# A change to a kernel

A Trainium2 kernel in Tile. Each change is traced through the code before it is run; then its result is given, and at the end why.

## The inputs

From the reference program:

~~~python
kernel_name = 'mk_perceiver_d2_seqx_r4_6a7776'
~~~

The reference program's inputs, by name, type and shape:

~~~text
x: float32 [16, 64, 256]
ctx_1024: float32 [16, 1024, 256]
L0_xattn_Wq: float32 [256, 16, 64]
L0_xattn_bq: float32 [16, 64]
L0_xattn_Wk: float32 [256, 16, 64]
L0_xattn_bk: float32 [16, 64]
L0_xattn_Wv: float32 [256, 16, 64]
L0_xattn_bv: float32 [16, 64]
L0_xattn_Wo: float32 [16, 64, 256]
L0_xattn_bo: float32 [256]
L0_attn_wq: float32 [256, 64]
L0_attn_bq: float32 [64]
L0_attn_wqc: float32 [64, 128]
L0_attn_bqc: float32 [128]
L0_attn_wqr: float32 [256, 128]
L0_attn_bqr: float32 [128]
L0_attn_wkv: float32 [256, 64]
L0_attn_bkv: float32 [64]
L0_attn_wkr: float32 [256, 128]
L0_attn_bkr: float32 [128]
L0_attn_wkc: float32 [64, 128]
L0_attn_bkc: float32 [128]
L0_attn_wv: float32 [64, 256]
L0_attn_bv: float32 [256]
L0_attn_wo: float32 [256, 256]
L0_attn_bo: float32 [256]
L0_ffn_theta: float32 [256, 256]
L0_ffn_phi: float32 [256, 256]
L0_ffn_theta_noise: float32 [256, 256]
L0_ffn_phi_noise: float32 [256, 256]
L1_xattn_gamma_x: float32 [256]
L1_xattn_beta_x: float32 [256]
L1_xattn_gamma_l: float32 [256]
L1_xattn_beta_l: float32 [256]
L1_xattn_Wq: float32 [256, 512]
L1_xattn_Wkv: float32 [256, 1024]
L1_xattn_Wo: float32 [512, 256]
L1_attn_Wq: float32 [256, 1024]
L1_attn_Wk: float32 [256, 1024]
L1_attn_Wv: float32 [256, 1024]
L1_attn_Wpost: float32 [1024, 256]
L1_ffn_Wr: float32 [256, 8]
L1_ffn_W1: float32 [8, 256, 1024]
L1_ffn_W2: float32 [8, 1024, 256]
~~~

## The kernel

This version passes the check below. Parts that the changes do not touch are left out, as marked.

~~~python
from contextlib import ExitStack
import concourse.bass as bass
import concourse.tile as tile
from concourse import mybir
from concourse.masks import make_identity
from concourse._compat import with_exitstack
F32 = mybir.dt.float32
AF = mybir.ActivationFunctionType
ALU = mybir.AluOpType
AX = mybir.AxisListType
P = 128
B, M, D = 16, 64, 256
NTOK = B * M
NT = NTOK // P
NC = D // P
N = 1024
NKT = N // P
EPS = 1e-5
MASKED = -3.0e38
TWO_PI = 6.283185307179586
# ... lines 21 to 28 stand in the diff
NROWB = 2048
A_WQ, A_WKV, A_WQR, A_WQRS, A_WKR, A_WKRS = 0, 64, 128, 256, 384, 512
K2_COS, K2_SIN, K2_CAUSAL, K2_HEAD, K2_HALF = 0, 64, 128, 192, 200
NK2 = 456
K6_TRI, K6_IOTA, K6_COL, K6_DESC, K6_SEL = 0, 128, 256, 257, 265
NK6 = 1289
@with_exitstack
def kernel_body(
    ctx: ExitStack,
    tc: tile.TileContext,
    x: bass.AP,
    context: bass.AP,
    cols_in: bass.AP,
    rows_in: bass.AP,
# ... lines 43 to 49 stand in the diff
    x_wv: bass.AP,
    x_wo: bass.AP,
    a_w1: bass.AP,
    a_w2: bass.AP,
    a_wo: bass.AP,
    f_w: bass.AP,
    l_wq: bass.AP,
    l_wkv: bass.AP,
    l_wo: bass.AP,
    s_wq: bass.AP,
    s_wk: bass.AP,
    s_wv: bass.AP,
    s_wo: bass.AP,
    m_wr: bass.AP,
    m_w1: bass.AP,
    m_w2: bass.AP,
    out: bass.AP,
):
    nc = tc.nc
    glob = ctx.enter_context(tc.tile_pool(name="glob", bufs=1))
    small = ctx.enter_context(tc.tile_pool(name="small", bufs=4))
    ps = ctx.enter_context(tc.tile_pool(name="ps", bufs=3, space=bass.MemoryType.PSUM))
    xs = glob.tile([P, NT, D], F32, tag="xs", name="xs")
    ident = glob.tile([P, P], F32, tag="ident", name="ident")
# ... lines 74 to 79 stand in the diff
        if n % 2:
            nc.scalar.copy(dst, src)
        else:
            nc.vector.tensor_copy(dst, src)
    def load_weight(pool, w, name):
        t = pool.tile([P, w.shape[0] // P, w.shape[1]], F32, tag="w", name=name)
        nc.gpsimd.dma_start(out=t, in_=w.rearrange("(c p) n -> p c n", p=P))
        return t
    def inverse_std(dst, var):
        nc.scalar.activation(dst, var, AF.Sqrt, bias=eps, scale=1.0)
        nc.vector.reciprocal(dst, dst)
    def layer_norm(pool, src, dst, key, n=NT):
        st = pool.tile([P, n, 6], F32, tag="ln_st", name=f"st_{key}")
        mv = pool.tile([P, n, 2], F32, tag="ln_mv", name=f"mv_{key}")
        rstd = pool.tile([P, n], F32, tag="ln_rstd", name=f"rstd_{key}")
        for t in range(n):
            nc.vector.bn_stats(st[:, t, :], src[:, t, :])
            nc.vector.bn_aggr(mv[:, t, :], st[:, t, :])
        inverse_std(rstd, mv[:, :, 1])
        for t in range(n):
            nc.vector.tensor_scalar(
                dst[:, t, :], src[:, t, :], mv[:, t, 0:1], rstd[:, t : t + 1],
                ALU.subtract, ALU.mult,
            )
    def turn_tile(pool, xn, key, gain=None, shift=None):
        hT = pool.tile([P, NC, P], F32, tag="hT", name=f"hT_{key}")
        pt = bank([P, NC, P], f"lnT_{key}")
        for c in range(NC):
            nc.tensor.transpose(pt[:, c, :], xn[:, 0, c * P : (c + 1) * P], ident)
        if gain is None:
            nc.vector.tensor_copy(hT, pt)
        else:
            for c in range(NC):
                nc.scalar.activation(
                    hT[:, c, :], pt[:, c, :], AF.Identity,
                    bias=cols[:, shift + c : shift + c + 1],
                    scale=cols[:, gain + c : gain + c + 1],
                )
        return hT
    def project_tile(dst, w, w0, m, hT):
        for c in range(NC):
            nc.tensor.matmul(
                dst, lhsT=w[:, c, w0 : w0 + m], rhs=hT[:, c, :],
                start=(c == 0), stop=(c == NC - 1),
            )
    def soft_exp(pool, s, n, key):
        nmax = small.tile([P, 1], F32, tag="nmax", name=f"nmax_{key}")
        nc.vector.tensor_reduce(nmax, s, AX.X, ALU.max, negate=True)
        pr = pool.tile([P, n], F32, tag="pr", name=f"pr_{key}")
        total = small.tile([P, 1], F32, tag="total", name=f"total_{key}")
        nc.scalar.activation(pr, s, AF.Exp, bias=nmax, scale=1.0, accum_out=total)
        return pr, total
    def soft_norm(pr, total, key):
# ... lines 133 to 156 stand in the diff
    make_identity(nc, ident)
    nc.gpsimd.memset(eps, EPS)
    wq1 = load_weight(wpool, x_wq, "wq1")
    ctx_tiles = {0: load_ctx(0)}
    wkT1 = load_weight(wpool, x_wk, "wkT1")
    nc.sync.dma_start(out=xs[:, 1:, :], in_=x3[:, 1:, :])
    rows = side.tile([P, NROW], F32, tag="rows", name="rows")
    k2 = side.tile([P, NK2], F32, tag="k2", name="k2")
# ... lines 165 to 171 left out
    def norm_x(t):
        xn_x[t] = x_h.tile([P, 1, D], F32, tag="xn_x", name=f"xn_x_{t}")
        layer_norm(x_h, xs[:, t : t + 1, :], xn_x[t], f"x_{t}", 1)
    norm_x(0)
    hT_x[0] = turn_tile(x_h, xn_x.pop(0), "x_0")
    with tc.tile_pool(name="x_start", bufs=1) as sp:
        rowsb = sp.tile([P, NROWB], F32, tag="rowsb", name="rowsb")
        nc.gpsimd.dma_start(out=rowsb, in_=rowsb_in.broadcast_to([P, NROWB]))
        wv1 = load_weight(wpool, x_wv, "wv1")
        ctx_tiles[1] = load_ctx(1)
        wo1 = load_weight(wpool, x_wo, "wo1")
        nc.gpsimd.dma_start(out=rows, in_=rows_in.broadcast_to([P, NROW]))
# ... lines 184 to 191 left out
        nc.gpsimd.tensor_tensor(
            prod, wq1, bk_row.unsqueeze(1).broadcast_to([P, NC, 1024]), ALU.mult
        )
        nc.vector.tensor_reduce(wqb, prod.rearrange("p c (h e) -> p c h e", e=64), AX.X, ALU.add)
        prod2 = sp.tile([P, 1024], F32, tag="prod2", name="x_prod2")
        nc.gpsimd.tensor_tensor(prod2, rowsb[:, R_XBQ : R_XBQ + 1024], bk_row, ALU.mult)
        nc.vector.tensor_reduce(bqk, prod2.rearrange("p (h e) -> p h e", e=64), AX.X, ALU.add)
        nc.vector.tensor_scalar(wqb, wqb, 0.125, None, ALU.mult)
        nc.vector.tensor_scalar(bqk, bqk, 0.125, None, ALU.mult)
        turns = sp.tile([P, NC, 2, D], F32, tag="turns", name="f_turns")
        for k in range(2):
            nc.gpsimd.tensor_tensor(
                wcs[:, :, k, :], fw[:, :, 2 * k, :], fw[:, :, 2 * k + 1, :], ALU.add
# ... lines 205 to 210 left out
        for part in (6.28125, 1.9350051879882812e-03, 3.0199160617950838e-07):
# ... lines 212 to 224 left out
    def small_stages(t):
        v = {}
        def norm(key):
            v["xn"] = a_one.tile([P, 1, D], F32, tag="xn", name=f"xn_{key}_{t}")
            layer_norm(a_one, xs[:, t : t + 1, :], v["xn"], f"{key}_{t}", 1)
        def turn(key):
            v["hT"] = turn_tile(a_one, v["xn"], f"{key}_{t}")
        def project():
            hT = v["hT"]
# ... lines 234 to 247 left out
            qT = a_one.tile([P, 2, P], F32, tag="qT", name=f"a_qT_{t}")
            kT = a_one.tile([P, 2, P], F32, tag="kT", name=f"a_kT_{t}")
# ... lines 250 to 286 left out
            v["oT"] = a_one.tile([P, 2, P], F32, tag="oT", name=f"a_oT_{t}")
# ... lines 288 to 299 left out
            pr = a_two.tile([P, 8, 64], F32, tag="pr", name=f"a_pr_{t}_{g}")
# ... lines 301 to 319 left out
            v["pT", g] = a_one.tile([P, 4, P], F32, tag="pT", name=f"a_pT_{t}_{g}")
# ... lines 321 to 369 left out
    st = ExitStack()
    two = st.enter_context(tc.tile_pool(name="x_two", bufs=2))
    one = st.enter_context(tc.tile_pool(name="x_one", bufs=1))
    ps_s = st.enter_context(tc.tile_pool(name="x_ps_s", bufs=2, space=bass.MemoryType.PSUM))
    ps_o = st.enter_context(tc.tile_pool(name="x_ps_o", bufs=1, space=bass.MemoryType.PSUM))
    NPAIR = 8
    NSTEP = B * NPAIR
    PER_TILE = 2 * NPAIR
    ctxT, qT, qk, kb, pT, acc, pct, oT, probs = {}, {}, {}, {}, {}, {}, {}, {}, {}
    def queries(t, g):
        if g == 0:
            qT[t] = one.tile([P, NPAIR, P], F32, tag="qT", name=f"x_qT_{t}")
        pq = bank([P, 4, P], f"x_pq_{t}_{g}")
        for j in range(4):
            i = 4 * g + j
            for c in range(NC):
                nc.tensor.matmul(
                    pq[:, j, :], lhsT=wq1[:, c, i * P : (i + 1) * P],
                    rhs=hT_x[t][:, c, :],
                    start=(c == 0), stop=(c == NC - 1),
                )
        for j in range(4):
            i = 4 * g + j
            nc.vector.tensor_scalar(
                qT[t][:, i, :], pq[:, j, :], cols[:, C_XBQ + i : C_XBQ + i + 1], 0.125,
                ALU.add, ALU.mult,
            )
    def key_bias(t):
        kb[t] = two.tile([P, 2, NPAIR], F32, tag="kb", name=f"x_kb_{t}")
        pb = bank([P, NPAIR, 2], f"x_pb_{t}")
# ... lines 400 to 436 left out
        pt = bank([P, 4, P], f"ctxT_{b}_{g}")
# ... lines 438 to 444 left out
    def scores(s):
        b, i = divmod(s, NPAIR)
        t, u = divmod(b, 2)
        sc = ps_s.tile([P, N], F32, tag="s", name=f"x_s_{s}")
        for n in range(2):
            for c in range(NC):
                nc.tensor.matmul(
                    sc[:, n * 512 : (n + 1) * 512],
                    lhsT=qk[t][:, c, u, 2 * i : 2 * i + 2, :].rearrange("p h q -> p (h q)"),
                    rhs=ctxT[b][:, c, n * 512 : (n + 1) * 512],
                    start=(c == 0), stop=(c == NC - 1),
                )
        nmax = small.tile([P, 1], F32, tag="nmax", name=f"nmax_x_{s}")
        nc.vector.tensor_reduce(nmax, sc, AX.X, ALU.max, negate=True)
        add = kb[t][:, u, i : i + 1]
        shift = small.tile([P, 1], F32, tag="shift", name=f"shift_x_{s}")
        nc.vector.scalar_tensor_tensor(shift, nmax, add, add, ALU.subtract, ALU.add)
        pr = two.tile([P, N], F32, tag="pr", name=f"pr_x_{s}")
        total = small.tile([P, 1], F32, tag="total", name=f"total_x_{s}")
        nc.scalar.activation(pr, sc, AF.Exp, bias=shift, scale=1.0, accum_out=total)
        probs[s] = pr, total
    def turn_probs(s):
        pr, total = probs.pop(s)
        soft_norm(pr, total, f"x_{s}")
        w, j = divmod(s, 2)
        if j == 0:
            pT[w] = two.tile([P, NKT, 2, P], F32, tag="pT", name=f"x_pT_{w}")
        for h in range(2):
            pt = bank([P, 4, P], f"x_pt_{s}_{h}")
            for k in range(4):
                kk = 4 * h + k
                nc.tensor.transpose(pt[:, k, :], pr[:, kk * P : (kk + 1) * P], ident)
            copy(h, pT[w][:, 4 * h : 4 * h + 4, j, :], pt)
    def gather(w, c):
        b, j = divmod(w, NPAIR // 2)
        t, u = divmod(b, 2)
        if u == 0 and j == 0 and c == 0:
            pct[t] = one.tile([P, NC, 16, P], F32, tag="pct", name=f"x_pct_{t}")
        if c == 0:
            acc[w] = ps_o.tile([P, NC, 4, M], F32, tag="o", name=f"x_po_{w}")
        for k in range(NKT):
            nc.tensor.matmul(
                acc[w][:, c], lhsT=ctx_tiles[b][k // 4][:, k % 4, c * P : (c + 1) * P],
                rhs=pT[w][:, k], start=(k == 0), stop=(k == NKT - 1),
            )
        if c == NC - 1:
            nc.scalar.copy(
                pct[t][:, :, 4 * j : 4 * j + 4, u * M : (u + 1) * M], acc.pop(w)
            )
            del pT[w]
    def values(t, g):
        if g == 0:
            oT[t] = one.tile([P, NPAIR, P], F32, tag="oT", name=f"x_oT_{t}")
        pv = bank([P, 4, P], f"x_pv_{t}_{g}")
        for j in range(4):
            i = 4 * g + j
            for c in range(NC):
                for h in range(2):
                    e0 = i * P + 64 * h
                    nc.tensor.matmul(
                        pv[64 * h : 64 * h + 64, j, :], lhsT=wv1[:, c, e0 : e0 + 64],
                        rhs=pct[t][:, c, 2 * i + h, :],
                        start=(c == 0), stop=(c == NC - 1),
                    )
        bv = cols[:, C_XBV + 4 * g : C_XBV + 4 * g + 4]
        nc.vector.tensor_tensor(
            oT[t][:, 4 * g : 4 * g + 4, :], pv, bv.unsqueeze(2).broadcast_to([P, 4, P]), ALU.add
        )
    def output(t):
        po = bank([P, D], f"x_out_{t}")
        for i in range(NPAIR):
            nc.tensor.matmul(
                po, lhsT=oT[t][:, i, :], rhs=wo1[:, i, :],
                start=(i == 0), stop=(i == NPAIR - 1),
            )
        nc.vector.tensor_tensor(xs[:, t, :], po, xs[:, t, :], ALU.add)
        nc.gpsimd.tensor_tensor(
            xs[:, t, :], xs[:, t, :], rows[:, R_XBO : R_XBO + D], ALU.add
        )
    for g in range(2):
        queries(0, g)
    for g in range(4):
        turn_context(0, g)
    for g in range(4):
        absorb(0, g)
    key_bias(0)
    scores(0)
    pieces = []
    for s in range(NSTEP):
        b, i = divmod(s, NPAIR)
# ... lines 535 to 540 stand in the diff
        if s >= 2:
            gather((s - 2) // 2, s % 2)
        if b + 1 < B and i % 2 == 0:
            turn_context(b + 1, i // 2)
        if t and at in (2, 3):
            values(t - 1, at - 2)
        if t and at == 4:
            output(t - 1)
            pieces = small_stages(t - 1)
        elif pieces:
            pieces.pop(0)()
        if t + 1 < NT:
            if at == 5:
                norm_x(t + 1)
                hT_x[t + 1] = turn_tile(x_h, xn_x.pop(t + 1), f"x_{t + 1}")
            elif at in (7, 8):
                queries(t + 1, at - 7)
            elif at == 9:
                key_bias(t + 1)
            elif 10 <= at < 14:
                absorb(t + 1, at - 10)
    assert not pieces
    for c in range(NC):
        gather(NSTEP // 2 - 1, c)
    for g in range(2):
        values(NT - 1, g)
    output(NT - 1)
    pieces = small_stages(NT - 1)
    st.close()
    stx.close()
# ... lines 571 to 627 stand in the diff
            if hh >= NHALF:
                return
            if g == 0:
                cnT[hh] = two.tile([P, NC, 512], F32, tag="cnT", name=f"l_cnT_{hh}")
            pt = bank([P, NC, 2, P], f"l_pt_{qq}")
# ... lines 633 to 643 stand in the diff
                return
            b, n = divmod(hh, 2)
            at = slice(n * 512, (n + 1) * 512)
            for i in (2 * g, 2 * g + 1):
                kr2 = kT[b, i, n] = kp.tile([P, 512], F32, tag="kT", name=f"l_kT_{b}_{i}_{n}")
                pk = bank([P, 512], f"l_pk_{kk}_{i}")
                for c in range(NC):
                    nc.tensor.matmul(
                        pk, lhsT=wkv4[:, c, i * P : (i + 1) * P], rhs=cnT[hh][:, c, :],
# ... lines 653 to 659 stand in the diff
                    nc.sync.dma_start(
                        out=ks[32 * r : 32 * r + 32, :], in_=kr[32 * o : 32 * o + 32, :]
                    )
# ... lines 663 to 769 stand in the diff
                nc.tensor.matmul(
                    po, lhsT=oT[t][:, i, :], rhs=wo4[:, i, :],
                    start=(i == 0), stop=(i == NPAIR - 1),
                )
            nc.vector.tensor_tensor(xs[:, t, :], po, xs[:, t, :], ALU.add)
# ... lines 775 to 789 stand in the diff
            issue_one()
            keys(kk)
            if kk % 2 == 0:
# ... lines 793 to 805 stand in the diff
                gather((s - 2) // 2, s % 2)
            turn_context(s + 6)
            keys(s + 5)
            issue_one()
            if t and at == 2:
# ... lines 811 to 828 stand in the diff
    wo5 = load_weight(wpool, s_wo, "wo5")
    hT = stw.enter_context(tc.tile_pool(name="hT", bufs=1)).tile([P, NC, NTOK], F32, tag="hT", name="hT")
    def transpose_tokens(src, key):
        for n in range(2):
            for c in range(NC):
                pt = bank([P, 4, P], f"lnT_{key}_{n}_{c}")
                for k in range(4):
                    nc.tensor.transpose(
                        pt[:, k, :], src[:, 4 * n + k, c * P : (c + 1) * P], ident
                    )
                copy(c, hT[:, c, n * 512 : (n + 1) * 512], pt.rearrange("p k t -> p (k t)"))
    def project(dst, w, w0, m, rhs_n):
        for c in range(NC):
            nc.tensor.matmul(
                dst, lhsT=w[:, c, w0 : w0 + m], rhs=hT[:, c, rhs_n * 512 : (rhs_n + 1) * 512],
                start=(c == 0), stop=(c == NC - 1),
            )
    with ExitStack() as st:
        one = st.enter_context(tc.tile_pool(name="s_one", bufs=1))
        two = st.enter_context(tc.tile_pool(name="s_two", bufs=2))
        ps_s = st.enter_context(tc.tile_pool(name="s_ps_s", bufs=1, space=bass.MemoryType.PSUM))
        NPAIR = 8
        xn = one.tile([P, NT, D], F32, tag="xn", name="xn5")
        layer_norm(one, xs, xn, "s")
        transpose_tokens(xn, "s")
        qbd = one.tile([P, NPAIR, 8, P], F32, tag="qbd", name="s_qbd")
        nc.gpsimd.memset(qbd, 0.0)
        oT = one.tile([P, NPAIR, NTOK], F32, tag="oT", name="s_oT")
        scored = {}
        def projections(n):
            kT = one.tile([P, NPAIR, 512], F32, tag="kT", name=f"s_kT_{n}")
            v = one.tile([P, 4, 1024], F32, tag="v", name=f"s_v_{n}")
            for i in range(NPAIR):
                pq = bank([P, 512], f"s_pq_{n}_{i}")
                project(pq, wq5, i * P, P, n)
                for h in range(2):
                    r = slice(64 * h, 64 * h + 64)
                    copy(h, qbd[r, i, :, r], pq[r].rearrange("p (b q) -> p b q", q=M))
                pk = bank([P, 512], f"s_pk_{n}_{i}")
                project(pk, wk5, i * P, P, n)
                nc.vector.tensor_scalar(kT[:, i, :], pk, 0.125, None, ALU.mult)
            for k in range(4):
                t = 4 * n + k
                for j in range(2):
                    pv = bank([P, 512], f"s_pv_{n}_{k}_{j}")
                    for c in range(NC):
                        nc.tensor.matmul(
                            pv, lhsT=hT[:, c, t * P : (t + 1) * P],
# ... lines 877 to 881 left out
        def self_scores(t, kT):
            k = t % 4
            sc = ps_s.tile([P, 1536], F32, tag="s", name=f"s_s_{t}")
# ... lines 885 to 893 left out
            pr = two.tile([P, 16, M], F32, tag="pr", name=f"s_pr_{t}")
# ... lines 895 to 899 left out
        def self_attend(t, v):
            k = t % 4
            pr = scored.pop(t)
# ... lines 903 to 906 left out
            for g in range(2):
                pt = bank([P, 4, P], f"s_pt_{t}_{g}")
# ... lines 909 to 913 left out
                pT = two.tile([P, 4, P], F32, tag="pT", name=f"s_pT_{t}_{g}")
# ... lines 915 to 946 left out
    NE, FF = m_w1.shape[0], m_w1.shape[2]
# ... lines 948 to 952 left out
    with ExitStack() as st:
        one = st.enter_context(tc.tile_pool(name="m_one", bufs=1))
        two = st.enter_context(tc.tile_pool(name="m_two", bufs=2))
# ... lines 956 to 962 left out
        xn = one.tile([P, NT, D], F32, tag="xn", name="xn6")
# ... lines 964 to 991 left out
        pr = bank([P, NT, NE], "m_rank")
        nc.tensor.matmul(pr, lhsT=k6[:, K6_TRI : K6_TRI + P], rhs=flat, start=True, stop=True)
        pn = bank([P, NT, NE], "m_count")
        nc.tensor.matmul(pn, lhsT=ones, rhs=flat, start=True, stop=True)
        before = one.tile([P, NT, NE], F32, tag="before", name="m_before")
        slot = one.tile([P, NT, NE], F32, tag="slot", name="m_slot")
# ... lines 998 to 1030 left out
        for e in range(NE):
# ... lines 1032 to 1043 left out
            for n in range(2):
                pb = bank([P, 512], f"m_pb_{e}_{n}")
                nc.tensor.matmul(
                    pb, lhsT=k6[0:NE, K6_SEL + e * P : K6_SEL + (e + 1) * P],
# ... lines 1048 to 1073 left out
def _constants(np):
    f = np.float32
    def rope(length, dim):
        inv = f(1.0) / f(10000.0) ** (np.arange(0, dim, 2, dtype=f) / f(dim))
        freqs = np.arange(length, dtype=f)[:, None] * inv[None, :]
        emb = np.concatenate([freqs, freqs], axis=-1)
        sign = np.where(np.arange(dim) < dim // 2, f(-1.0), f(1.0))
        return np.cos(emb).astype(f), (np.sin(emb) * sign).astype(f)
    row, feat = np.arange(P), np.arange(D)
    k2 = np.zeros((P, NK2), f)
    cos, sin = rope(M, P)
    k2[:, K2_COS : K2_COS + 64] = cos.T
    k2[:, K2_SIN : K2_SIN + 64] = sin.T
    k2[:, K2_CAUSAL : K2_CAUSAL + 64] = np.where(
        np.arange(M)[None, :] <= row[:, None] % M, f(0.0), f(MASKED)
    )
    k2[:, K2_HEAD : K2_HEAD + 8] = row[:, None] // 16 == np.arange(8)[None, :]
    k2[:, K2_HALF : K2_HALF + D] = (feat[None, :] // 16) % 2 == row[:, None] // 64
    k4 = np.concatenate([np.concatenate([a.T, a.T], axis=0) for a in rope(N, 64)], axis=1)
    k6 = np.zeros((P, NK6), f)
# ... lines 1094 to 1096 left out
    k6[:, K6_DESC : K6_DESC + 8] = 8 - np.arange(8)
    for e in range(8):
        k6[e, K6_SEL + e * P : K6_SEL + (e + 1) * P] = 1.0
    return k2, np.ascontiguousarray(k4), k6
def _layout(np, a):
    def columns(v, n):
        v = np.reshape(v, (-1,))
        return v.reshape(n, -1).T
    def tall(v):
        c = np.zeros((P, 1), np.float32)
        c[: v.size, 0] = v
        return c
    def swapped(w):
        return np.concatenate([w[..., P // 2 :], w[..., : P // 2]], axis=-1)
    cols = np.concatenate(
        [
            columns(a["L0_xattn_bq"], 8),
            columns(a["L0_xattn_bv"], 8),
            tall(a["L0_attn_bq"]),
            tall(a["L0_attn_bkv"]),
            tall(a["L0_attn_bqc"]),
            tall(a["L0_attn_bkc"]),
            tall(a["L0_attn_bqr"]),
            tall(swapped(a["L0_attn_bqr"])),
            tall(a["L0_attn_bkr"]),
# ... lines 1122 to 1127 stand in the diff
    rows = np.concatenate(
        [
            a["L0_xattn_bo"],
            a["L0_attn_bv"],
            a["L0_attn_bo"],
        ]
    )[None, :]
# ... lines 1135 to 1143 stand in the diff
        ("x", a["x"].reshape(NTOK, D)),
        ("context", a["ctx_1024"]),
        ("cols", cols),
        ("rows", rows),
# ... lines 1148 to 1154 stand in the diff
        ("x_wv", a["L0_xattn_Wv"].reshape(D, -1)),
        ("x_wo", a["L0_xattn_Wo"].reshape(-1, D)),
        (
            "a_w1",
            np.concatenate(
                [a["L0_attn_wq"], a["L0_attn_wkv"], wqr, swapped(wqr), wkr, swapped(wkr)], axis=1
            ),
        ),
        ("a_w2", np.concatenate([a["L0_attn_wqc"], a["L0_attn_wkc"], a["L0_attn_wv"]], axis=1)),
        ("a_wo", a["L0_attn_wo"]),
        (
            "f_w",
            np.concatenate(
# ... lines 1168 to 1176 left out
        ("l_wq", a["L1_xattn_Wq"]),
        ("l_wkv", a["L1_xattn_Wkv"]),
        ("l_wo", a["L1_xattn_Wo"]),
# ... lines 1180 to 1187 left out
def kernel(**inputs):
# ... lines 1189 to 1195 left out
    for name, a in _layout(_np, {k: _np.asarray(v) for k, v in inputs.items()}):
        a = _np.ascontiguousarray(a)
        arrays[f"in_{name}_dram"] = a
        args.append(
# ... lines 1200 to 1208 left out
~~~

## The check

Each version is built for the chip and then run in the instruction-level simulator with its race detector on. The run must end, and the outputs must be finite and agree with the reference within bounds. A version can fail by a data race, a semaphore race, a deadlock, NaN or inf, wrong values, a read of memory that it has not written, or a refusal by the build. The simulator fills memory that was never written with NaN and refuses most reads of bytes that still belong to an earlier tile. Tile gives a tile its slot at its first write; tiles of one tag take their slots in the order in which the code first writes them, while other ready work may be reordered; a deadlock over slots is found when the kernel is built.

## Change 1, to the kernel above

~~~diff
--- before.py
+++ after.py
@@ -21,8 +21,8 @@
 ROUND = 12582912.0
 C_XBQ, C_XBV = 0, 8
 C_BQ, C_BKV, C_BQC, C_BKC, C_BQR, C_BQRS, C_BKR, C_BKRS = range(16, 24)
-C_GL, C_BL = 24, 26
-NCOL = 28
+C_GL, C_BL, C_GX, C_BX = 24, 26, 28, 30
+NCOL = 32
 R_XBO, R_BV, R_BO = 0, 256, 512
 NROW = 768
 R_XBK, R_XBQ = 0, 1024
@@ -43,7 +43,6 @@
     rowsb_in: bass.AP,
     k2_in: bass.AP,
     k4_in: bass.AP,
-    rows4_in: bass.AP,
     k6_in: bass.AP,
     x_wq: bass.AP,
     x_wk: bass.AP,
@@ -74,6 +73,7 @@
     cols = glob.tile([P, NCOL], F32, tag="cols", name="cols")
     eps = glob.tile([P, 1], F32, tag="eps", name="eps")
     cstat = glob.tile([P, B * NKT, 2], F32, tag="cstat", name="cstat")
+    cshift, crstd = cstat[:, :, 0], cstat[:, :, 1]
     def bank(shape, name):
         return ps.tile(shape, F32, tag="p", name=name)
     def copy(n, dst, src):
@@ -133,24 +133,25 @@
         inv = small.tile([P, 1], F32, tag="inv", name=f"inv_{key}")
         nc.vector.reciprocal(inv, total)
         nc.vector.tensor_scalar(pr, pr, inv, None, ALU.mult)
+    wpool = ctx.enter_context(tc.tile_pool(name="wbig", bufs=4))
+    stc = ExitStack()
+    cpool = stc.enter_context(tc.tile_pool(name="ctx", bufs=6))
     stx = ExitStack()
-    wpool = stx.enter_context(tc.tile_pool(name="wx", bufs=4))
-    cpool = stx.enter_context(tc.tile_pool(name="ctx", bufs=6))
     x_h = stx.enter_context(tc.tile_pool(name="x_h", bufs=2))
     early = ExitStack()
     side = early.enter_context(tc.tile_pool(name="side", bufs=1, side="right"))
     a_one = early.enter_context(tc.tile_pool(name="a_one", bufs=1, side="right"))
     a_two = early.enter_context(tc.tile_pool(name="a_two", bufs=2, side="right"))
+    def load_half(pool, b, h, name, t=None):
+        if t is None:
+            t = pool.tile([P, 4, D], F32, tag="ctx", name=f"{name}_{b}_{h}")
+        nc.sync.dma_start(
+            out=t,
+            in_=context[b, h * 512 : (h + 1) * 512, :].rearrange("(t p) d -> p t d", p=P),
+        )
+        return t
     def load_ctx(b):
-        halves = []
-        for h in range(2):
-            t = cpool.tile([P, 4, D], F32, tag="ctx", name=f"ctx_{b}_{h}")
-            nc.sync.dma_start(
-                out=t,
-                in_=context[b, h * 512 : (h + 1) * 512, :].rearrange("(t p) d -> p t d", p=P),
-            )
-            halves.append(t)
-        return halves
+        return [load_half(cpool, b, h, "ctx") for h in range(2)]
     x3 = x.rearrange("(t p) d -> p t d", p=P)
     nc.sync.dma_start(out=xs[:, 0, :], in_=x3[:, 0, :])
     nc.sync.dma_start(out=cols, in_=cols_in)
@@ -535,6 +536,24 @@
         t, at = divmod(s, PER_TILE)
         if i == 2 and b + 2 < B:
             ctx_tiles[b + 2] = load_ctx(b + 2)
+        if s == NSTEP - PER_TILE + 2:
+            wkv4 = load_weight(wpool, l_wkv, "wkv4")
+            wqo4 = wpool.tile([P, NC, 1024], F32, tag="w", name="wqo4")
+            nc.gpsimd.dma_start(
+                out=wqo4[:, 0, :].rearrange("p (c n) -> p c n", c=NC),
+                in_=l_wq.rearrange("(c p) n -> p c n", p=P),
+            )
+            nc.gpsimd.dma_start(
+                out=wqo4[:, 1, :].rearrange("p (c n) -> p c n", n=D),
+                in_=l_wo.rearrange("(c p) n -> p c n", p=P),
+            )
+            raw = {hh: load_half(cpool, hh // 2, hh % 2, "l_ctx") for hh in range(2)}
+        if s == NSTEP - 6:
+            raw[2] = load_half(cpool, 1, 0, "l_ctx")
+            inverse_std(crstd, crstd)
+            nc.vector.scalar_tensor_tensor(
+                cshift, cshift, -1.0, crstd, ALU.mult, ALU.mult
+            )
         if s + 1 < NSTEP:
             scores(s + 1)
         turn_probs(s)
@@ -571,57 +590,40 @@
     with ExitStack() as st:
         one = st.enter_context(tc.tile_pool(name="l_one", bufs=1))
         two = st.enter_context(tc.tile_pool(name="l_two", bufs=2))
-        cnp = st.enter_context(tc.tile_pool(name="l_cn", bufs=6))
+        prp = st.enter_context(tc.tile_pool(name="l_pr", bufs=3))
         kp = st.enter_context(tc.tile_pool(name="l_k", bufs=10))
-        cpool = st.enter_context(tc.tile_pool(name="l_ctx", bufs=3))
-        ps_s = st.enter_context(tc.tile_pool(name="l_ps_s", bufs=1, space=bass.MemoryType.PSUM))
+        ps_s = st.enter_context(tc.tile_pool(name="l_ps_s", bufs=2, space=bass.MemoryType.PSUM))
         ps_o = st.enter_context(tc.tile_pool(name="l_ps_o", bufs=1, space=bass.MemoryType.PSUM))
         NPAIR = 4
         NSTEP = B * NPAIR
         NHALF = 2 * B
         PER_TILE = 2 * NPAIR
-        NK = N + M
-        wkv4 = one.tile([P, NC, 1024], F32, tag="wkv4", name="wkv4")
-        nc.gpsimd.dma_start(out=wkv4, in_=l_wkv.rearrange("(c p) n -> p c n", p=P))
-        k4 = one.tile([P, 2, N], F32, tag="k4", name="k4")
+        k4 = wpool.tile([P, 2, N], F32, tag="w", name="k4")
         nc.sync.dma_start(out=k4, in_=k4_in.rearrange("p (u n) -> p u n", u=2))
-        grow = one.tile([P, 4, D], F32, tag="grow", name="grow")
-        nc.sync.dma_start(
-            out=grow, in_=rows4_in.rearrange("o (k d) -> o k d", k=4).broadcast_to([P, 4, D])
+        spare = wpool.tile([P, 2, 4, D], F32, tag="w", name="l_ctx_spare")
+        wq4 = wqo4[:, 0, :].rearrange("p (c n) -> p c n", c=NC)
+        wo4 = wqo4[:, 1, :].rearrange("p (c n) -> p c n", n=D)
+        eps2 = one.tile([P, 1], F32, tag="eps2", name="l_eps2")
+        nc.gpsimd.memset(eps2, EPS * EPS)
+        blx = one.tile([P, NC], F32, tag="blx", name="l_blx")
+        nc.vector.tensor_tensor(
+            blx, cols[:, C_BL : C_BL + NC], cols[:, C_BX : C_BX + NC], ALU.subtract
         )
-        wq4 = one.tile([P, NC, 512], F32, tag="wq4", name="wq4")
-        nc.gpsimd.dma_start(out=wq4, in_=l_wq.rearrange("(c p) n -> p c n", p=P))
-        wo4 = one.tile([P, 4, D], F32, tag="wo4", name="wo4")
-        nc.gpsimd.dma_start(out=wo4, in_=l_wo.rearrange("(c p) n -> p c n", p=P))
-        crstd = one.tile([P, B * NKT], F32, tag="crstd", name="crstd")
-        inverse_std(crstd, cstat[:, :, 1])
-        raw, cn, cnT, kT, qbd, klat, pT, acc, pct, oT, probs = ({} for _ in range(11))
+        cnT, kT, qT, klat, vlat, pT, acc, pct, oT, probs = ({} for _ in range(10))
         xn, hT = {}, {}
         def fetch(hh):
-            if hh in raw or hh >= NHALF:
-                return
-            t = cpool.tile([P, 4, D], F32, tag="ctx", name=f"l_ctx_{hh}")
-            b, h = divmod(hh, 2)
-            nc.sync.dma_start(
-                out=t, in_=context[b, h * 512 : (h + 1) * 512, :].rearrange("(t p) d -> p t d", p=P)
-            )
-            raw[hh] = t
+            if hh not in raw and hh < NHALF:
+                b, h = divmod(hh, 2)
+                raw[hh] = load_half(cpool, b, h, "l_ctx", spare[:, hh // 4 % 2] if hh % 4 == 3 else None)
         def normalise(qq):
             hh, g = divmod(qq, 2)
             if hh >= NHALF:
                 return
-            if g == 0:
-                cn[hh] = cnp.tile([P, 4, D], F32, tag="cn", name=f"l_cn_{hh}")
             for k in (2 * g, 2 * g + 1):
                 at = 4 * hh + k
-                nc.vector.tensor_scalar(
-                    cn[hh][:, k, :], raw[hh][:, k, :], cstat[:, at, 0:1], crstd[:, at : at + 1],
-                    ALU.subtract, ALU.mult,
-                )
-            part = cn[hh][:, 2 * g : 2 * g + 2, :]
-            for k, op in ((0, ALU.mult), (1, ALU.add)):
-                nc.gpsimd.tensor_tensor(
-                    part, part, grow[:, k, :].unsqueeze(1).broadcast_to([P, 2, D]), op
+                nc.scalar.activation(
+                    raw[hh][:, k, :], raw[hh][:, k, :], AF.Identity,
+                    bias=cshift[:, at : at + 1], scale=crstd[:, at : at + 1],
                 )
         def turn_context(qq):
             hh, g = divmod(qq, 2)
@@ -633,11 +635,25 @@
             for c in range(NC):
                 for k in range(2):
                     nc.tensor.transpose(
-                        pt[:, c, k, :], cn[hh][:, 2 * g + k, c * P : (c + 1) * P], ident
+                        pt[:, c, k, :], raw[hh][:, 2 * g + k, c * P : (c + 1) * P], ident
                     )
-            nc.scalar.copy(
-                cnT[hh][:, :, g * 256 : (g + 1) * 256].rearrange("p c (k t) -> p c k t", k=2), pt
-            )
+            for c in range(NC):
+                nc.scalar.activation(
+                    cnT[hh][:, c, g * 256 : (g + 1) * 256],
+                    pt[:, c].rearrange("p k t -> p (k t)"), AF.Identity,
+                    scale=cols[:, C_GX + c : C_GX + c + 1],
+                )
+        bkv = one.tile([P, 8], F32, tag="bkv", name="l_bkv")
+        def shifts():
+            pb = bank([P, 8], "l_pb")
+            for i in range(8):
+                for c in range(NC):
+                    nc.tensor.matmul(
+                        pb[:, i : i + 1], lhsT=wkv4[:, c, i * P : (i + 1) * P],
+                        rhs=cols[:, C_BX + c : C_BX + c + 1],
+                        start=(c == 0), stop=(c == NC - 1),
+                    )
+            nc.vector.tensor_copy(bkv, pb)
         def keys(kk):
             hh, g = divmod(kk, 2)
             if hh >= NHALF:
@@ -653,7 +669,7 @@
                         start=(c == 0), stop=(c == NC - 1),
                     )
                 kr = two.tile([P, 512], F32, tag="kr", name=f"l_kr_{kk}_{i}")
-                nc.scalar.copy(kr, pk)
+                nc.scalar.activation(kr, pk, AF.Identity, bias=bkv[:, i : i + 1])
                 ks = two.tile([P, 512], F32, tag="ks", name=f"l_ks_{kk}_{i}")
                 for r in range(4):
                     o = r ^ 1
@@ -663,107 +679,176 @@
                 nc.vector.tensor_tensor(kr2, kr, k4[:, 0, at], ALU.mult)
                 nc.gpsimd.tensor_tensor(ks, ks, k4[:, 1, at], ALU.mult)
                 nc.vector.tensor_tensor(kr2, kr2, ks, ALU.add)
+        mv_l = {}
+        def latent_stats(t):
+            st6 = two.tile([P, 6], F32, tag="ln_st", name=f"st_l_{t}")
+            mv_l[t] = two.tile([P, 2], F32, tag="ln_mv", name=f"mv_l_{t}")
+            nc.vector.bn_stats(st6, xs[:, t, :])
+            nc.vector.bn_aggr(mv_l[t], st6)
         def latents(t):
-            xn[t] = two.tile([P, 1, D], F32, tag="xn", name=f"l_xn_{t}")
-            layer_norm(two, xs[:, t : t + 1, :], xn[t], f"l0_{t}", 1)
-            layer_norm(two, xn[t], xn[t], f"l1_{t}", 1)
-            hT[t] = turn_tile(two, xn[t], f"l_{t}", C_GL, C_BL)
-            for k, op in ((2, ALU.mult), (3, ALU.add)):
-                nc.gpsimd.tensor_tensor(xn[t][:, 0, :], xn[t][:, 0, :], grow[:, k, :], op)
+            rstd = two.tile([P, 1], F32, tag="ln_rstd", name=f"rstd_l_{t}")
+            mv = mv_l.pop(t)
+            nc.scalar.activation(rstd, mv[:, 1:2], AF.Sqrt, bias=eps2, scale=1.0 + EPS)
+            nc.vector.reciprocal(rstd, rstd)
+            xn[t] = two.tile([P, D], F32, tag="xn", name=f"l_xn_{t}")
+            nc.vector.tensor_scalar(
+                xn[t], xs[:, t, :], mv[:, 0:1], rstd, ALU.subtract, ALU.mult
+            )
+        def turn_latents(t):
+            pt = bank([P, NC, P], f"lnT_l_{t}")
+            for c in range(NC):
+                nc.tensor.transpose(pt[:, c, :], xn[t][:, c * P : (c + 1) * P], ident)
+            hT[t] = one.tile([P, 2, NC, P], F32, tag="hT", name=f"hT_l_{t}")
+            for k in range(2):
+                for c in range(NC):
+                    nc.scalar.activation(
+                        hT[t][:, k, c, :], pt[:, c, :], AF.Identity,
+                        bias=cols[:, C_BL + c : C_BL + c + 1] if k == 0 else blx[:, c : c + 1],
+                        scale=cols[:, C_GL + c : C_GL + c + 1],
+                    )
         def queries(t):
-            qbd[t] = two.tile([P, NPAIR, 2, P], F32, tag="qbd", name=f"l_qbd_{t}")
-            nc.gpsimd.memset(qbd[t], 0.0)
-            pq = bank([P, NPAIR, P], f"l_pq_{t}")
-            for i in range(NPAIR):
-                for c in range(NC):
+            qT[t] = two.tile([P, NPAIR, P], F32, tag="qT", name=f"l_qT_{t}")
+            klat[t] = two.tile([P, NPAIR, P], F32, tag="klat", name=f"l_klat_{t}")
+            for w, key in ((wq4, "pq"), (wkv4, "pkl")):
+                pq = bank([P, NPAIR, P], f"l_{key}_{t}")
+                for i in range(NPAIR):
+                    for c in range(NC):
+                        nc.tensor.matmul(
+                            pq[:, i, :], lhsT=w[:, c, i * P : (i + 1) * P], rhs=hT[t][:, 0, c, :],
+                            start=(c == 0), stop=(c == NC - 1),
+                        )
+                if key == "pq":
+                    nc.scalar.mul(qT[t], pq, 0.125)
+                else:
+                    nc.vector.tensor_copy(klat[t], pq)
+        def latent_values(t):
+            vlat[t] = two.tile([P, 512], F32, tag="vlat", name=f"l_vlat_{t}")
+            pv = bank([P, 512], f"l_pvl_{t}")
+            for c in range(NC):
+                nc.tensor.matmul(
+                    pv, lhsT=hT[t][:, 1, c, :], rhs=wkv4[:, c, 512:1024],
+                    start=(c == 0), stop=(c == NC - 1),
+                )
+            nc.scalar.copy(vlat[t], pv)
+        plat = [
+            one.tile([P, 2 * NPAIR, P], F32, tag=f"plat{k}", name=f"l_plat_{k}") for k in range(2)
+        ]
+        for k in range(2):
+            nc.gpsimd.memset(plat[k], 0.0)
+        def scores(w):
+            b, g = divmod(w, 2)
+            t, u = divmod(b, 2)
+            at = slice(u * M, (u + 1) * M)
+            sc = [ps_s.tile([P, N], F32, tag="s", name=f"l_s_{w}_{h}") for h in range(2)]
+            sl = bank([P, 2, M], f"l_sl_{w}")
+            def lat(h):
+                r = slice(64 * h, 64 * h + 64)
+                for j in range(2):
                     nc.tensor.matmul(
-                        pq[:, i, :], lhsT=wq4[:, c, i * P : (i + 1) * P], rhs=hT[t][:, c, :],
-                        start=(c == 0), stop=(c == NC - 1),
+                        sl[64 * j : 64 * j + 64, h, :], lhsT=qT[t][r, 2 * g + j, at],
+                        rhs=klat[t][r, 2 * g + j, at], start=True, stop=True,
                     )
+            lat(0)
+            for n in range(2):
+                for j in range(2):
+                    k = kT.pop((b, 2 * g + j, n))
+                    for h in range(2):
+                        r = slice(64 * h, 64 * h + 64)
+                        nc.tensor.matmul(
+                            sc[h][64 * j : 64 * j + 64, n * 512 : (n + 1) * 512],
+                            lhsT=qT[t][r, 2 * g + j, at], rhs=k[r, :], start=True, stop=True,
+                        )
+            lat(1)
+            nmax = small.tile([P, 2], F32, tag="nmax2", name=f"nmax_l_{w}")
+            nmaxl = small.tile([P, 2], F32, tag="nmaxl", name=f"nmaxl_l_{w}")
+            nc.vector.tensor_reduce(nmaxl, sl, AX.X, ALU.max, negate=True)
+            total = small.tile([P, 2], F32, tag="total2", name=f"total_l_{w}")
+            totall = small.tile([P, 2], F32, tag="totall", name=f"totall_l_{w}")
+            prl = two.tile([P, 2, M], F32, tag="prl", name=f"prl_l_{w}")
+            pr = []
             for h in range(2):
-                r = slice(64 * h, 64 * h + 64)
-                nc.scalar.mul(
-                    qbd[t][r, :, :, r], pq[r].rearrange("p i (u q) -> p i u q", q=M), 0.125
-                )
-            klat[t] = two.tile([P, NPAIR, P], F32, tag="klat", name=f"l_klat_{t}")
-            pk = bank([P, NPAIR, P], f"l_pkl_{t}")
-            for i in range(NPAIR):
-                for c in range(NC):
-                    nc.tensor.matmul(
-                        pk[:, i, :], lhsT=wkv4[:, c, i * P : (i + 1) * P], rhs=hT[t][:, c, :],
-                        start=(c == 0), stop=(c == NC - 1),
+                one_h = slice(h, h + 1)
+                nc.vector.tensor_reduce(nmax[:, one_h], sc[h], AX.X, ALU.max, negate=True)
+                nc.vector.tensor_tensor(nmax[:, one_h], nmax[:, one_h], nmaxl[:, one_h], ALU.min)
+                pr.append(prp.tile([P, N], F32, tag="pr", name=f"pr_l_{w}_{h}"))
+                nc.scalar.activation(
+                    pr[h], sc[h], AF.Exp, bias=nmax[:, one_h], scale=1.0, accum_out=total[:, one_h]
+                )
+                nc.scalar.activation(
+                    prl[:, h, :], sl[:, h, :], AF.Exp, bias=nmax[:, one_h], scale=1.0,
+                    accum_out=totall[:, one_h],
+                )
+            probs[w] = pr, prl, total, totall
+        def turn_probs(s):
+            w, h = divmod(s, 2)
+            b, g = divmod(w, 2)
+            t, u = divmod(b, 2)
+            pr, prl, total, totall = probs[w]
+            if h == 0:
+                nc.vector.tensor_tensor(total, total, totall, ALU.add)
+                nc.vector.reciprocal(total, total)
+                pT[w] = two.tile([P, NKT, 2, P], F32, tag="pT", name=f"l_pT_{w}")
+            nc.vector.tensor_scalar(pr[h], pr[h], total[:, h : h + 1], None, ALU.mult)
+            for e in range(2):
+                pt = bank([P, 4, P], f"l_ptp_{s}_{e}")
+                for k in range(4):
+                    kk = 4 * e + k
+                    nc.tensor.transpose(pt[:, k, :], pr[h][:, kk * P : (kk + 1) * P], ident)
+                copy(e, pT[w][:, 4 * e : 4 * e + 4, h, :], pt)
+            if h == 1:
+                nc.vector.tensor_tensor(
+                    prl, prl, total.unsqueeze(2).broadcast_to([P, 2, M]), ALU.mult
+                )
+                pt = bank([P, 2, M], f"l_ptl_{w}")
+                nc.tensor.transpose(
+                    pt.rearrange("p j q -> p (j q)"), prl.rearrange("p h k -> p (h k)"), ident
+                )
+                for e in range(2):
+                    copy(
+                        e,
+                        plat[t % 2][64 * u : 64 * u + 64, :, u * M : (u + 1) * M].rearrange(
+                            "p (i h) q -> p i h q", h=2
+                        )[:, 2 * g : 2 * g + 2, e, :],
+                        pt[64 * e : 64 * e + 64],
                     )
-            nc.vector.tensor_copy(klat[t], pk)
-        def scores(s):
-            b, i = divmod(s, NPAIR)
+                del probs[w]
+        def gather(w, c):
+            b, g = divmod(w, 2)
             t, u = divmod(b, 2)
-            sc = ps_s.tile([P, 1536], F32, tag="s", name=f"l_s_{s}")
-            for n in range(3):
-                nc.tensor.matmul(
-                    sc[:, n * 512 : (n + 1) * 512] if n < 2 else sc[:, N:NK],
-                    lhsT=qbd[t][:, i, u, :],
-                    rhs=kT.pop((b, i, n)) if n < 2
-                    else klat[t][:, i, u * M : (u + 1) * M],
-                    start=True, stop=True,
-                )
-            probs[s] = soft_exp(two, sc[:, :NK], NK, f"l_{s}")
-        plat = [
-            [one.tile([P, 2, P], F32, tag=f"plat{u}{w}", name=f"l_plat_{u}_{w}") for w in range(2)]
-            for u in range(2)
-        ]
-        for u in range(2):
-            for w in range(2):
-                nc.gpsimd.memset(plat[u][w], 0.0)
-        def turn_probs(s):
-            pr, total = probs.pop(s)
-            soft_norm(pr, total, f"l_{s}")
-            w, j = divmod(s, 2)
-            u = (s // NPAIR) % 2
-            if j == 0:
-                pT[w] = two.tile([P, NKT, 2, P], F32, tag="pT", name=f"l_pT_{w}")
-            for h in range(2):
-                pt = bank([P, 4, P], f"l_pt_{s}_{h}")
-                for k in range(4):
-                    kk = 4 * h + k
-                    nc.tensor.transpose(pt[:, k, :], pr[:, kk * P : (kk + 1) * P], ident)
-                copy(h, pT[w][:, 4 * h : 4 * h + 4, j, :], pt)
-            pt = bank([64, P], f"l_ptl_{s}")
-            nc.tensor.transpose(pt, pr[:, N:NK], ident)
-            nc.vector.tensor_copy(plat[u][w % 2][64 * u : 64 * u + 64, j, :], pt)
-        def gather(w, c):
-            b, j = divmod(w, NPAIR // 2)
-            t, u = divmod(b, 2)
-            if u == 0 and j == 0 and c == 0:
+            if w % 4 == 0 and c == 0:
                 pct[t] = one.tile([P, NC, 8, P], F32, tag="pct", name=f"l_pct_{t}")
             if c == 0:
                 acc[w] = ps_o.tile([P, NC, 4, M], F32, tag="o", name=f"l_po_{w}")
             f = slice(c * P, (c + 1) * P)
             for k in range(NKT):
                 nc.tensor.matmul(
-                    acc[w][:, c], lhsT=cn[2 * b + k // 4][:, k % 4, f], rhs=pT[w][:, k],
-                    start=(k == 0), stop=False,
-                )
-            nc.tensor.matmul(
-                acc[w][:, c], lhsT=xn[t][:, 0, f], rhs=plat[u][w % 2], start=False, stop=True
+                    acc[w][:, c], lhsT=raw[2 * b + k // 4][:, k % 4, f], rhs=pT[w][:, k],
+                    start=(k == 0), stop=(k == NKT - 1),
+                )
+            nc.scalar.activation(
+                pct[t][:, c, 4 * g : 4 * g + 4, u * M : (u + 1) * M], acc[w][:, c], AF.Identity,
+                scale=cols[:, C_GX + c : C_GX + c + 1],
             )
             if c == NC - 1:
-                nc.scalar.copy(
-                    pct[t][:, :, 4 * j : 4 * j + 4, u * M : (u + 1) * M], acc.pop(w)
-                )
-                del pT[w]
+                del pT[w], acc[w]
         def values(t):
             oT[t] = one.tile([P, NPAIR, P], F32, tag="oT", name=f"l_oT_{t}")
             pv = bank([P, NPAIR, P], f"l_pv_{t}")
             for i in range(NPAIR):
-                for c in range(NC):
+                for c in range(NC + 1):
                     for h in range(2):
-                        e0 = 512 + i * P + 64 * h
+                        e0 = i * P + 64 * h
+                        slot = 4 * (i // 2) + 2 * h + i % 2
                         nc.tensor.matmul(
-                            pv[64 * h : 64 * h + 64, i, :], lhsT=wkv4[:, c, e0 : e0 + 64],
-                            rhs=pct[t][:, c, 2 * i + h, :],
-                            start=(c == 0), stop=(c == NC - 1),
+                            pv[64 * h : 64 * h + 64, i, :],
+                            lhsT=wkv4[:, c, 512 + e0 : 576 + e0] if c < NC
+                            else vlat[t][:, e0 : e0 + 64],
+                            rhs=pct[t][:, c, slot, :] if c < NC else plat[t % 2][:, 2 * i + h, :],
+                            start=(c == 0), stop=(c == NC),
                         )
-            nc.vector.tensor_copy(oT[t], pv)
+            nc.vector.tensor_tensor(
+                oT[t], pv, bkv[:, 4:8].unsqueeze(2).broadcast_to([P, NPAIR, P]), ALU.add
+            )
         def output(t):
             po = bank([P, D], f"l_out_{t}")
             for i in range(NPAIR):
@@ -775,15 +860,16 @@
         def issue_one():
             if pieces:
                 pieces.pop(0)()
-        for hh in range(3):
-            fetch(hh)
+        fetch(3)
+        latent_stats(0)
         latents(0)
+        shifts()
         for qq in range(2):
             normalise(qq)
             turn_context(qq)
         issue_one()
+        turn_latents(0)
         queries(0)
-        fetch(3)
         for qq in range(2, 7):
             normalise(qq)
         for kk in range(5):
@@ -793,13 +879,15 @@
                 for qq in (kk + 2, kk + 3):
                     if qq < 6:
                         turn_context(qq)
+            if kk == 1:
+                latent_values(0)
         scores(0)
         for s in range(NSTEP):
             t, at = divmod(s, PER_TILE)
             if s % 2 == 0:
                 fetch((s + 8) // 2)
-            if s + 1 < NSTEP:
-                scores(s + 1)
+            if s % 2 and s + 1 < NSTEP:
+                scores((s + 1) // 2)
             turn_probs(s)
             normalise(s + 7)
             if s >= 2:
@@ -811,18 +899,25 @@
                 values(t - 1)
             if t and at == 3:
                 output(t - 1)
-            if t + 1 < NT and at == 3:
-                latents(t + 1)
-            if t + 1 < NT and at == 5:
-                queries(t + 1)
+            if t + 1 < NT:
+                if at == 2:
+                    latent_stats(t + 1)
+                elif at == 3:
+                    latents(t + 1)
+                elif at == 4:
+                    turn_latents(t + 1)
+                elif at == 5:
+                    queries(t + 1)
+                elif at == 6:
+                    latent_values(t + 1)
         assert not pieces
         for c in range(NC):
             gather(NSTEP // 2 - 1, c)
         values(NT - 1)
         output(NT - 1)
     early.close()
+    stc.close()
     stw = ctx.enter_context(ExitStack())
-    wpool = stw.enter_context(tc.tile_pool(name="wbig", bufs=4))
     wq5 = load_weight(wpool, s_wq, "wq5")
     wk5 = load_weight(wpool, s_wk, "wk5")
     wv5 = load_weight(wpool, s_wv, "wv5")
@@ -1122,6 +1217,8 @@
             tall(swapped(a["L0_attn_bkr"])),
             columns(a["L1_xattn_gamma_l"], 2),
             columns(a["L1_xattn_beta_l"], 2),
+            columns(a["L1_xattn_gamma_x"], 2),
+            columns(a["L1_xattn_beta_x"], 2),
         ],
         axis=1,
     )
@@ -1135,9 +1232,6 @@
     rowsb = np.concatenate(
         [np.reshape(a["L0_xattn_bk"], (-1,)), np.reshape(a["L0_xattn_bq"], (-1,))]
     )[None, :]
-    rows4 = np.concatenate(
-        [a["L1_xattn_gamma_x"], a["L1_xattn_beta_x"], a["L1_xattn_gamma_l"], a["L1_xattn_beta_l"]]
-    )[None, :]
     k2, k4, k6 = _constants(np)
     wqr, wkr = a["L0_attn_wqr"], a["L0_attn_wkr"]
     return [
@@ -1148,7 +1242,6 @@
         ("rowsb", rowsb),
         ("k2", k2),
         ("k4", k4),
-        ("rows4", rows4),
         ("k6", k6),
         ("x_wq", a["L0_xattn_Wq"].reshape(D, -1)),
         ("x_wk", a["L0_xattn_Wk"].reshape(D, -1).T),
~~~

### Trace

1. The diff, in order.
- `NCOL` goes 28 to 32, adding `C_GX, C_BX`; `rows4_in` goes.
- `cshift, crstd` become views of `cstat`.
- `wpool` (`wbig`, 4 slots, tag `w`) moves to `ctx`, and `cpool` (6 slots) to `stc`. `load_half` is new.
- Inside the x loop, `wkv4`, `wqo4` and `raw[0..2]` are prefetched, and `cstat` is finalised in place.
- In the l block: new pools; `k4` and `spare` come from `wpool`; `normalise` works in place; gains and shifts are folded into `cols`/`bkv`; `scores` works per `w` on 64-row operands; `gather`, `values`, `plat` and the latents are rewritten.
- The tail closes `stc`; the host layout gains two column blocks and loses `rows4`.

2. Host side. The columns are 8+8+8+2+2+2+2 = 32, and `C_GX` = 28 follows `beta_l` at 26. `rows4` leaves both the signature and the list at the same place, between k4 and k6. This agrees.

3. Slots of tag `w`: do the prefetches wait on a later reader? They are issued at s = 128-16+2 = 114. `wq1` is last read by `queries(7)` at s = 103, 104, and `wkT1`, a name suited to `absorb`/`key_bias`, has its last such calls at s = 105 to 109. The bodies of those two are left out. `k4` and `spare` follow and take the slots of `wv1` and `wo1`, whose readers `values(7)` and `output(7)` precede the l block. The four `s_` weights come after every l reader. No cycle.

4. Slots of tag `ctx`.
- `raw[0], raw[1]` at s = 114 replace batch 13, whose last gather is w = 55, c = 1 at s = 113.
- `raw[2]` at s = 122 replaces a half of batch 14, last gathered (w = 59) at s = 121.
- In l, hh = 3 goes to `spare[:, 0]`, hh = 4 is fetched at s = 0, hh = 7 at s = 6 to `spare[:, 1]`, and hh = 8 at s = 8 on the slot of hh = 0, last read by `gather(1,1)` at s = 5.
- hh = 11 rewrites `spare[:, 0]` at s = 14; batch 1 ended at s = 9.
- hh = 31 at s = 54 rewrites `spare[:, 1]`; hh = 23 (batch 11) ended at s = 49.

All reuse lies after the last read.

5. `cstat` finalised at s = 122: are all statistics in? The last x `turn_context` is batch 15 at s = 112 to 118. The lines that write `cstat` are left out; the old code read `cstat[:, :, 1]` as variance and subtracted column 0 as mean. New: `inverse_std(crstd, crstd)`, then `cshift` = -mean·rstd, so Identity(rstd·x + cshift) is the same normalisation.

6. Pipeline by hand. The prologue normalises qq 0 to 6 (hh 0 to 3, all loaded), turns 0 to 5, and runs keys 0 to 4. At s = 1, `normalise(8)` reads hh = 4, fetched at s = 0; `turn_context(7)` precedes `keys(6)`. `scores(w)` at s = 2w-1 needs keys up to 4b+2+g, while keys up to 2w+3 = 4b+2g+3 are done. kT slots: `keys(s+5)` needs the pair of kk = s. For s = 4b+1 it is popped by `scores(2b+1)` earlier in that very step; the other residues go earlier. Ten slots suffice.

7. `pr` has three slots. At s = 2w+1, `scores(w+1)` writes two while `pr(w,1)` is live; `pr(w,0)` was consumed by `turn_probs(2w)`. `prl`, `qT`, `klat` and `vlat` have two each and need no more. PSUM: 3 + 2·2 + 1 = 8 banks.

8. `pct` has bufs=1, and `gather(4t, 0)` at s = 8t+2 now writes `pct[t]` at c = 0, ahead of `values(t-1)` in the same step, which reads `pct[t-1]`. Deadlock? The write waits for the release of `pct[t-1]`, hence for the matmuls of `values(t-1)`. Those need `pct[t-1]`, `vlat`, `plat[(t-1)%2]`, `wkv4` and a `p` bank. Intervening banks belong to `turn_context` and `keys`, whose evacuations do not read `pct[t]`. `acc[4t]` is held, but nothing before `values(t-1)` wants `ps_o`. So there is no cycle, and other ready work may be placed before the blocked activation.

9. Row tiles. `sl` is one bank, written by `lat(0)` from rows 0-63 and `lat(1)` from rows 64-127. The Trainium skill's PSUM page says that different row tiles must not access one bank at the same time. Between the two stand eight 512-column matmuls. On tile (0,0), `sc[0]` n=0 and then n=1 follow `lat(0)`; likewise on (0,64) for j=1. The TensorE page has matmuls starting and completing in program order, so `lat(1)` starts only after the n=1 h=0 matmuls have started, which occupy the tiles that `lat(0)` used and follow a full n=0 stream there. The accesses are separated. `sc[0]` and `sc[1]`, where h alternates back to back, are different tiles and so different banks. Every product in them has start and stop true, so cleared bits lose no partial sum.

10. Index check. `pT[w][:, k]` is (h, j q), so `acc` runs 2h+j; `pct` slot 4g+2h+j equals `4 * (i // 2) + 2 * h + i % 2`. `pt` from `prl` has partitions (h k) and free (j q); the copies put head e into pair 2g+j. `plat` off-diagonal blocks stay at the memset zero and diagonal blocks are all rewritten each tile; t%2 keeps `values(t-1)` apart from tile t.

11. Arithmetic. Keys: gx in `cnT`, Wᵀbx added before rope. Values: ctx gives W·gx·Σp·x̂, latents use bl-bx, and `bkv[:, 4:8]` adds W·bx once since the probabilities sum to 1. Two layer norms collapse to 1/sqrt(v(1+eps)+eps²), as `eps2` and `scale=1.0 + EPS` give. `nmax` is the min of negated maxima; the totals add.

12. `values` accumulates c = 0..2 per i; h = 0 and 1 lie in different quadrants, and each i closes before the next start. `hT` has bufs=1: its last reader, `latent_values(t)`, precedes `turn_latents(t+1)`. `bkv` is written by `shifts()` before `keys(0)`. `latent_stats(7)` at s = 50 comes after the pieces of tile 7, one per step: an earlier tile's list had to drain within the 15 pops between two settings at `at == 4`.

13. Space in l: the kept `wbig` and `ctx` add 56 KiB, while the removed weights, `cn`, `l_ctx`, `qbd` and the smaller `pr` take away nearly the same. In the last block `wbig` stays as before unless left-out lines closed `stw`; that total cannot be formed.

14. Weighing. No fault was followed to a failure. The riskiest access is `sl` from two row tiles, closed by the `sc` matmuls placed between `lat(0)` and `lat(1)`; next is the early `pct[t]` write, which has no cycle. The forecast is a pass, with residual doubt on the detector's view of `sl` and on the unseen space at the end.

Verdict before the run: it passes the check (chance of passing: 84 in 100).

### Result

The version failed with a data race.

~~~text
PsumBankConflict: PSUM bank conflict (core 0): PE WRITE(l_sl_0_8407) and the earlier PE WRITE(l_sl_0_8407) both use PSUM bank 2, partitions 0-31, and nothing orders them: the earlier instruction is PE instruction #4024 and engine PE is only synchronized with PE instructions through #4019. PSUM collision: two Tensor Engine matmuls from different row tiles (stationary operands at SBUF partitions 0 and 64, tiling mode 64x64) write the same PSUM bank quadrant (partitions 0-63 and 0-63) without ordering. The PE array runs different row tiles of one tiling mode concurrently; on trn2 this is NRT error 1004 (PSUM_COLLISION) at 4 or more fp32 columns per matmul and silently wrong sums at 1-2 columns.
Prior Instruction I-8408 :  PE Matmult wait:S[Activation_49]>=619 out=[dt.float32@l_sl_0_8407_set:[[128, 64], [1, 64]]] in=[dt.float32@l_klat_0_8113_set:[[512, 64], [1, 64]], dt.float32@l_qT_0_8112_set:[[512, 64], [1, 64]]] start_tensor_calc=True stop_tensor_calc=True tile_size=(64, 64) tile_position=(0, 0) 
Current Instruction I-8418 :  PE Matmult out=[dt.float32@l_sl_0_8407_set+64:[[128, 64], [1, 64]]] in=[dt.float32@l_klat_0_8113_set+32768:[[512, 64], [1, 64]], dt.float32@l_qT_0_8112_set+32768:[[512, 64], [1, 64]]] start_tensor_calc=True stop_tensor_calc=True tile_size=(64, 64) tile_position=(64, 0) 
~~~

## Trying a fix

The message names two TensorE writes to `l_sl_0` in PSUM bank 2. The earlier, I-8408, PE instruction #4024, comes from row tile (0, 0); the later, I-8418, from (64, 0). They are the `j` = 0 matmuls of `lat(0)` and `lat(1)`. Eight `sc` matmuls stand between them, but PE is synchronized only through #4019. The change's line `sl = bank([P, 2, M], f"l_sl_{w}")` places both heads in one bank. A repair has to supply a bank per row tile, as `sc` already has. A wait between the halves would leave the shared bank in place. Other printed 64-row outputs contract over all 128 partitions, hence one row tile.

~~~diff
--- before.py
+++ after.py
@@ -741,10 +741,10 @@
             at = slice(u * M, (u + 1) * M)
             sc = [ps_s.tile([P, N], F32, tag="s", name=f"l_s_{w}_{h}") for h in range(2)]
-            sl = bank([P, 2, M], f"l_sl_{w}")
+            sl = [bank([P, M], f"l_sl_{w}_{h}") for h in range(2)]
             def lat(h):
                 r = slice(64 * h, 64 * h + 64)
                 for j in range(2):
                     nc.tensor.matmul(
-                        sl[64 * j : 64 * j + 64, h, :], lhsT=qT[t][r, 2 * g + j, at],
+                        sl[h][64 * j : 64 * j + 64, :], lhsT=qT[t][r, 2 * g + j, at],
                         rhs=klat[t][r, 2 * g + j, at], start=True, stop=True,
                     )
@@ -762,5 +762,6 @@
             nmax = small.tile([P, 2], F32, tag="nmax2", name=f"nmax_l_{w}")
             nmaxl = small.tile([P, 2], F32, tag="nmaxl", name=f"nmaxl_l_{w}")
-            nc.vector.tensor_reduce(nmaxl, sl, AX.X, ALU.max, negate=True)
+            for h in range(2):
+                nc.vector.tensor_reduce(nmaxl[:, h : h + 1], sl[h], AX.X, ALU.max, negate=True)
             total = small.tile([P, 2], F32, tag="total2", name=f"total_l_{w}")
             totall = small.tile([P, 2], F32, tag="totall", name=f"totall_l_{w}")
@@ -776,5 +777,5 @@
                 )
                 nc.scalar.activation(
-                    prl[:, h, :], sl[:, h, :], AF.Exp, bias=nmax[:, one_h], scale=1.0,
+                    prl[:, h, :], sl[h], AF.Exp, bias=nmax[:, one_h], scale=1.0,
                     accum_out=totall[:, one_h],
                 )
~~~

Each head's latent scores now own a bank, so no live bank receives both row tiles; reuse waits for the readers. PSUM stays at 3 + 4 + 1 = 8 banks. Two of the three `p` slots are held during `scores`, but their readers need no further `p` tile, so no slot cycle appears. Head columns of `nmaxl` and `prl` are unchanged. The remaining doubt is a later fault that the early stop hid. Chance of passing: 88 in 100.

The patched version passed the check.

The run confirms that one bank per head removes the race, and no second fault appeared; the patched version was not run on a chip. The patch cures the fault. "A repair has to supply a bank per row tile" is too strict: a wait of `lat(1)` for the completion of `lat(0)` would also order the two writes, and the shared bank could then stay. The patch gives up one of the three `p` slots while `sl` is live. "Other printed 64-row outputs contract over all 128 partitions" is false of `sc[h]`, which contracts the 64 rows of `r`; it is safe because each head has its own banks.

## Why change 1 failed

The rule is on the Trainium skill's PSUM page: different row tiles must not access one bank at the same time, and software must order them. Disjoint columns do not help. Before the change, `qbd` was zero-padded, so each score matmul contracted all 128 rows and the latent columns had one row tile.

On a chip, 64-column writes that overlap would raise error 1004. Whether the eight intervening matmuls always keep these apart was not run.

The trace in hindsight. Step 9 went wrong. It found the right bank and pair, and quoted the prohibition, then closed with "The accesses are separated." The TensorE page's program-order start and end does not say that one row tile has finished before another starts; the same page has tiles running concurrently. Nothing in `lat(0)`, the `sc` loop and `lat(1)` makes PE wait for its own earlier write. The row slice `r` and the single `bank([P, 2, M], ...)` showed the fault before the run.

Step 9's remark on `sc[0]` and `sc[1]` holds: each gets its own two banks, and their code stays in the patched version. Its point about lost partial sums is also sound but answers a different hazard. Step 14 repeated the mistaken closure. Step 13 wrongly counts `pr` among the savings: its tile shrinks from 4.25 to 4 KiB per partition, but three slots replace two, so it takes 12 KiB where it took 8.5; the failure did not turn on this.

To carry over. When a change splits a contraction into row tiles, here 64-row halves, list the start partition of every matmul's operands per PSUM tile; two row tiles of one tiling mode writing the same bank and quadrant need a real wait or an explicit drain between them, or separate banks, and matmuls queued between them are not a wait.
